# Image token tower with attention blocks, routed MoE and gated expert blocks

A Trainium2 kernel in raw Bass, and a series of changes to it. Each change is traced through the code, then its result is given.

The kernel embeds image patches and runs one linear-attention block, a mixture of shared and routed experts, and four softmax-attention expert blocks whose outputs are summed with per-image gates. Each attention block walks `ROUNDS`, a software pipeline over twelve (half, c, group) steps, with queries and keys of half 1 prepared in the `STAGE` and `PREPARE` rounds. PE fills two PSUM rings of four banks, `u_ring` (read mainly by `act`) and `w_ring` (read mainly by `dve`), counting fills on `u_full` and `d_full` and waiting for releases on `u_taken` and `d_taken`. `t1` and `t2` hold in turn queries and keys, centred values, squares and norm results, so their reuse rests on semaphores such as `dve_in`, `a_split` and `r_ready`. Every engine counts banks or increments for itself in program order, so all programs have to agree on the sequence.

## The inputs

The reference program's inputs, by name, type and shape:

~~~text
x: float32 [16, 3, 96, 96]
L0_tok_W1: float32 [768, 256]
L0_tok_b1: float32 [256]
L0_tok_W2: float32 [256, 256]
L0_tok_b2: float32 [256]
L0_attn_qkv_w: float32 [256, 768]
L0_attn_qkv_b: float32 [768]
L0_attn_out_w: float32 [256, 256]
L0_attn_out_b: float32 [256]
L0_attn_w1: float32 [256, 1024]
L0_attn_b1: float32 [1024]
L0_attn_w2: float32 [1024, 256]
L0_attn_b2: float32 [256]
L0_attn_g1: float32 [256]
L0_attn_be1: float32 [256]
L0_attn_g2: float32 [256]
L0_attn_be2: float32 [256]
L0_ffn_shared_up: float32 [2, 128, 256]
L0_ffn_shared_down: float32 [2, 256, 128]
L0_ffn_routed_up: float32 [16, 128, 256]
L0_ffn_routed_down: float32 [16, 256, 128]
L0_ffn_router_w: float32 [16, 256]
L1_attn_Wq: float32 [256, 256]
L1_attn_bq: float32 [256]
L1_attn_Wk: float32 [256, 256]
L1_attn_bk: float32 [256]
L1_attn_Wv: float32 [256, 256]
L1_attn_bv: float32 [256]
L1_attn_Wo: float32 [256, 256]
L1_attn_bo: float32 [256]
L1_ffn_in_proj_w: float32 [4, 768, 256]
L1_ffn_in_proj_b: float32 [4, 768]
L1_ffn_out_proj_w: float32 [4, 256, 256]
L1_ffn_out_proj_b: float32 [4, 256]
L1_ffn_ln1_w: float32 [4, 256]
L1_ffn_ln1_b: float32 [4, 256]
L1_ffn_lin1_w: float32 [4, 1024, 256]
L1_ffn_lin1_b: float32 [4, 1024]
L1_ffn_lin2_w: float32 [4, 256, 1024]
L1_ffn_lin2_b: float32 [4, 256]
L1_ffn_ln2_w: float32 [4, 256]
L1_ffn_ln2_b: float32 [4, 256]
L1_ffn_gate_w: float32 [4, 256]
L1_ffn_gate_b: float32 [4]
~~~

## The kernel

This version passes the check below. Parts that the changes do not touch are left out, as marked.

~~~python
from collections import Counter
from contextlib import ExitStack
import numpy as np
import concourse.bass as bass
from concourse import mybir
F32 = mybir.dt.float32
F32R = mybir.dt.float32r
ALU = mybir.AluOpType
ACT = mybir.ActivationFunctionType
AX = mybir.AxisListType
P = 128
D = 256
C = D // P
IMAGES = 16
TOK = 36
HALVES = 2
HI = IMAGES // HALVES
NT = HI * TOK
HD = 16
HC = P // HD
PATCH = 768
KP = PATCH // P
FF = 1024
ROUTED, SHARED, TOPK = 16, 2, 4
EXPERTS, TOP2 = 4, 2
LN_EPS = 1e-5
ATTN_EPS = 1e-6
GROUPS = [(0, 3), (3, 3), (6, 2)]
SLOTS = 3
PITCH = SLOTS * TOK
MARGIN = (SLOTS - 1) * TOK
PADDED = MARGIN + HI * PITCH
TILE = 512
RING = 5
STAGES = 2
RT = 96
RB = NT // RT
UB = 4
WB = 4
HID = 8
# ... lines 41 to 51 left out
TOK_TILES = (PATCH + D) * D // (P * TILE)
ATT_ALONE = 4 * D * D // (P * TILE)
BLOCK_TILES = ATT_ALONE + 2 * D * FF // (P * TILE)
MOE_TILES = SHARED + ROUTED
ATT_TILES = [TOK_TILES] + [TOK_TILES + BLOCK_TILES + MOE_TILES + ATT_ALONE + e * BLOCK_TILES for e in range(EXPERTS)]
K_MEAN = 0
K_BLOCK = K_MEAN + P
K_DELTA = K_BLOCK + PITCH
K_IDENT = K_DELTA + TOK
K_FIRST = K_IDENT + P
K_EYE8 = K_FIRST + RB * ROUTED
K_ONES = K_EYE8 + HI
K_SHAPE = K_ONES + P
# ... lines 65 to 75 left out
def build_tower(nc, patches, weights, biases, vbias, hbias, router, gate, gate_b, constants, out, mixed):
    bcol, nbias = bias_columns()
    tiles = weights.shape[1] // TILE
    with ExitStack() as ctx:
        def sb(name, shape, dt=F32):
            return ctx.enter_context(nc.sbuf_tensor(name, shape, dt))
        def sem(name):
            return ctx.enter_context(nc.semaphore(name))
        u_ring = [ctx.enter_context(nc.psum_tensor(f"u_ring{i}", [P, TILE], F32)) for i in range(UB)]
        w_ring = [ctx.enter_context(nc.psum_tensor(f"w_ring{i}", [P, TILE], F32)) for i in range(WB)]
# ... lines 86 to 132 left out
        with nc.sbuf_tensor("gb", [P, 2, NT], F32) as gb, \
                nc.sbuf_tensor("gth", [ROUTED, HALVES, NT], F32R) as gth, \
                nc.sbuf_tensor("gtl", [ROUTED, HALVES, NT], F32R) as gtl:
            pass
        qks = sb("qks", [P, C, 3, NT], F32R)
        with nc.sbuf_tensor("patch_raw", [P, HALVES, KP, NT], F32) as patch_raw, \
                nc.sbuf_tensor("patch_h", [P, HALVES, KP, NT], F32R) as patch_h, \
                nc.sbuf_tensor("patch_l", [P, HALVES, KP, NT], F32R) as patch_l:
            pass
        with nc.sbuf_tensor("head_products", [PITCH, 2, HD ** 3], F32) as head_products:
            pass
        qkx = sb("qkx", [P, HC, C, 3, NT], F32R)
        with nc.sbuf_tensor("av", [P, C, HC, NT], F32) as av:
# ... lines 146 to 186 left out
        out_ready = sem("out_ready")
        out_dma = sem("out_dma")
        flat = "p h c n -> p (h c n)"
        hb = xr[:].rearrange(flat)[:, 0:3 * D]
        hq = t2[0:PITCH].rearrange(flat)[:, 0:4 * D]
        hp = av[0:PITCH].rearrange("p c s n -> p (c s n)")[:, 0:HD ** 3]
        hv_p = head_products
        units = [(hv, g) for hv in range(HALVES) for g in range(len(GROUPS))]
        cube = [HD, HD, HD]
        SHARE = 6
        def value_products(u, heads):
            m, na = GROUPS[units[u][1]][1] * TOK, heads.stop - heads.start
            val = hq[0:m, D * (2 + u % 2):D * (3 + u % 2)].rearrange("p (b d) -> p d b", d=HD)
            shape = [m, na, HD, HD]
            return (hv_p[0:m, u % 2].rearrange("p (a d b) -> p a d b", a=HD, b=HD)[:, heads],
                    (h_s(u).rearrange("p (a b) -> p a b", b=HD)[:, heads].unsqueeze(2).to_broadcast(shape),
                     val.unsqueeze(1).to_broadcast(shape)))
        def h_s(u):
            return e_t[0:GROUPS[units[u][1]][1] * TOK, u % 2, 0:D]
        block = ctx.enter_context(nc.Block())
        def bc(name, i):
            return bias[:, bcol[name][0] + i:bcol[name][0] + i + 1]
        class Tally:
            def __init__(self, eng):
                self.eng, self.n = eng, Counter()
            def up(self, s, by=1):
                self.n[s.name] += by
                return s, by
            def more(self, s, by=1):
                self.n[s.name] += by
                self.eng.wait_ge(s, self.n[s.name])
            def own(self, s):
                self.eng.wait_ge(s, self.n[s.name])
            def room(self, s, used, size):
                if used >= size:
                    self.eng.wait_ge(s, used - size + 1)
        steps = [(hv, c, g) for hv in range(HALVES) for c in range(C) for g in range(len(GROUPS))]
        J, G = len(steps), len(GROUPS)
        ROUNDS = range(-2, J + 1)
        STAGE = {G - 3 + G * c: c for c in range(C)}
        PREPARE = {G - 2 + G * c: c for c in range(C)}
        N2_VAR = -1
        GATE_LOGITS = -2
        OUT_P = 2 * J // 3 + 1
        N1_VAR = OUT_P + 2
        FF_TILES = [("up", 0), ("up", 1), ("down", 0), ("up", 2), ("down", 1), ("down", 2), ("up", 3), ("down", 3)]
        LEAD, BETWEEN = 5, 3
        FF_REST = ([(1, i) for i in range(LEAD)]
                   + [(hv, i) for i in range(LEAD, len(FF_TILES)) for hv in range(HALVES)])
        FF_ORDER = [(0, i) for i in range(LEAD)] + FF_REST
        LATE = 2 * sum(way == "up" for way, _ in FF_TILES[BETWEEN:LEAD])
        made = [(hv, FF_TILES[i][1]) for hv, i in FF_ORDER if FF_TILES[i][0] == "up"]
        eaten = [(hv, FF_TILES[i][1]) for hv, i in FF_ORDER if FF_TILES[i][0] == "down"]
        aided = {blk: [i for i in range(ATT_TILES[blk] + ATT_ALONE + RING, ATT_TILES[blk] + BLOCK_TILES + RING - 1)
                       if i < tiles] for blk in range(1 + EXPERTS)}
        MOE_AHEAD, moe_tile = RING - 2, ATT_TILES[0] + BLOCK_TILES
        moe_aided = {e: moe_tile + e + MOE_AHEAD for e in range(1, MOE_TILES)}
        all_aided = list(range(STAGES)) + [i for blk in aided for i in aided[blk]] + list(moe_aided.values())
        EARLY = range(2, 1 + EXPERTS)
        def u_rounds(softmax, before, base):
            u, out = base + 2 * C, {}
            for j in ROUNDS:
                if 0 <= j + 1 < J:
                    u += 1
                    out["scores", steps[j + 1][:2]] = u
                u += softmax and 0 <= j < J
                if 0 <= j - 1 < J:
                    hv, c, g = steps[j - 1]
                    u += GROUPS[g][1]
                    out[hv, c] = u
                u += 2 * (j in STAGE) + HALVES * (before and j == N2_VAR) + (j == N1_VAR)
            return out, u + 2
        norm_u, ff_u = HALVES, HALVES * FF // P
# ... lines 260 to 268 left out
        def _(pool):
            def load(i):
                pool.dma_start(stage[:, i % STAGES], weights[:, TILE * i:TILE * (i + 1)]
                               ).then_inc(stage_dma[i % STAGES], 16)
            t = Tally(pool)
            def expand_v(c):
                for s in range(SLOTS):
                    r = slice(TOK * s, TOK * (s + 1))
                    g = sum(ni > s for _, ni in GROUPS)
                    to, come = (ap[:, 0:g].bitcast(F32).rearrange("p g (l d) -> p (g l) d", l=2)[:, :, P * c:P * (c + 1)]
                                for ap in (vm[r, s], vs[r]))
                    pool.dma_start(to, come).then_inc(v_dma[c], 16)
# ... lines 281 to 286 left out
            for i in range(tiles):
                if i == ATT_TILES[0] + 3:
                    pool.wait_ge(u_full, HALVES * C)
                    nc.gpsimd.memset(qkx[:].bitcast(F32), 0.0).then_inc(zeroed, 1)
                if i == ATT_TILES[1] - ATT_ALONE + RING:
                    for u, (hv, g) in enumerate(units):
# ... lines 293 to 297 left out
                        if mine == HD:
                            pool.wait_ge(h_mixed, 2 * u + 1)
                            nc.gpsimd.tensor_tensor(p4[..., 0:HD // 2], p4[..., 0:HD // 2], p4[..., HD // 2:],
                                                    ALU.add).then_inc(h_mixed, 1)
                    pool.wait_ge(ho_ready, len(units))
                    nc.gpsimd.memset(qkx[:].bitcast(F32).rearrange("p s c i n -> p (s c i n)")[:, 0:2 * HD ** 3], 0.0
                                     ).then_inc(zeroed, 1)
                if i in first_tile:
                    blk, part = first_tile[i]
                    if part == 0:
# ... lines 308 to 310 left out
                        t.more(v_split)
                        pool.wait_ge(u_taken, av_full[blk][0, 0])
                        expand_v(0)
                    else:
                        pool.wait_ge(u_taken, av_full[blk][0, 1])
                        expand_v(1)
                raw = stage[:, i % STAGES]
# ... lines 318 to 331 left out
        def _(sp):
# ... lines 333 to 336 left out
            for dst, src in ((kshape, constants), (bias, biases), (rt_raw, router), (gt, gate)):
                sp.dma_start(dst[:], src).then_inc(k_dma, 16)
            sp.dma_start(gtb[:], gate_b.partition_broadcast(P)).then_inc(k_dma, 16)
            sp.dma_start(patch_raw[:, 1], patches[1]).then_inc(patch_dma[1], 16)
            sp.dma_start(vb[:, 0], vbias[0].partition_broadcast(P)).then_inc(vb_dma, 16)
            for n in range(1 + EXPERTS):
# ... lines 343 to 357 left out
                def extract(blk, hv, c):
                    sp.wait_ge(u_taken, av_full[blk][hv, c])
                    for s in range(HC):
                        r = slice(HD * s, HD * (s + 1))
                        sp.dma_start(t1[r, hv, c], av[r, c, s]).then_inc(av_dma[hv][c], 16)
                if n == 1:
                    sp.wait_ge(zeroed, 4)
                def expand(c, scored=None):
                    t.more(qk_split)
                    if scored:
                        sp.wait_ge(u_taken, scored)
                    for s in range(HC):
                        r = slice(HD * s, HD * (s + 1))
                        sp.dma_start(qkx[r, s, c].bitcast(F32), qks[r, c].bitcast(F32)).then_inc(qk_dma[c], 16)
# ... lines 372 to 393 left out
        def _(pe):
            t = Tally(pe)
            n = Counter()
            def u_bank():
                t.room(u_taken, n["u"], UB)
                n["u"] += 1
                return u_ring[(n["u"] - 1) % UB]
            def d_bank():
                t.room(d_taken, n["d"], WB)
                n["d"] += 1
                return w_ring[(n["d"] - 1) % WB]
# ... lines 405 to 414 left out
            def tile(i):
                pe.wait_ge(w_ready, 2 * (n["tile"] + i + 1))
                return (n["tile"] + i) % RING
            def done(k):
                n["tile"] += k
                n["tiles_done"] += k
            def w(s, col, width=P):
                return wh[:, s, col:col + width], wl[:, s, col:col + width]
            def a(hv, k, cols=slice(0, NT)):
                return ah[:, hv, k, cols], al[:, hv, k, cols]
            def feature_mean(o, src, full):
                for k in range(C):
                    last = nc.tensor.matmul(o[:, 0:NT], kshape[:, K_MEAN:K_MEAN + P], src[:, k],
                                            start=(k == 0), stop=(k == C - 1))
                last.then_inc(full, 1)
            def mean(src, hv, added=None):
                if added:
                    pe.wait_ge(d_taken, added)
                else:
                    t.more(norm_in)
                feature_mean(d_bank(), src[:, hv], d_full)
            def variance(hv):
                t.more(squared)
                feature_mean(u_bank(), t2[:, hv], u_full)
            def norms(src, residual):
                ends = [n["d"] - C * (HALVES - 1 - hv) if residual else None for hv in range(HALVES)]
                for hv in range(HALVES):
                    mean(src, hv, ends[hv])
                for hv in range(HALVES):
                    variance(hv)
            def linear2(hv, s, bank, full):
                for m in range(2):
                    o = bank()[:, 0:NT]
                    for k in range(C):
                        last = product(o, w(s, P * (2 * m + k)), a(hv, k), k == 0, k == C - 1)
                    last.then_inc(full, 1)
                return last
            def prepare(hv, c, with_v=True, with_qk=True, ahead=0):
                if with_qk:
                    if c == 0:
                        t.more(a_split)
                    for i in range(2):
                        s, o = tile(ahead + i), u_bank()[:, 0:NT]
                        for k in range(C):
                            last = product(o, w(s, P * (C * c + k)), a(hv, k), k == 0, k == C - 1)
                        last.then_inc(u_full, 1)
                if c == 0 and with_v:
                    s = tile(2)
                    for i0, ni in GROUPS:
                        o = d_bank()[0:ni * TOK, 0:D]
                        for k in range(C):
                            last = product(o, a(hv, k, slice(TOK * i0, TOK * (i0 + ni))),
                                           w(s, D * k, D), k == 0, k == C - 1)
                        last.then_inc(d_full, 1)
# ... lines 469 to 476 left out
            def spread_gates():
                t.more(wx_ready)
                for hv in range(HALVES):
                    nc.tensor.matmul(d_bank()[:, 0:EXPERTS * HI], kshape[0:HI, K_ONES:K_ONES + P],
                                     wx[:, hv].rearrange("i e j -> i (e j)"), start=True, stop=True).then_inc(d_full, 1)
            def attention(blk):
                softmax, before = blk > 0, blk > 1
                first, xr_before = n["tile"], n["d"]
                scores = {}
                def out_proj(hv):
                    t.more(a_split)
                    n["tile"] = first + 3
                    linear2(hv, tile(0), d_bank, d_full)
                    n["tile"] = first
                    return n["d"]
                def images(step):
                    hv, c, g = step
                    i0, ni = GROUPS[g]
                    for i in range(ni):
                        at = PITCH * (i0 + i) + MARGIN - TOK * i
                        yield (slice(at, at + ni * TOK), slice(TOK * (i0 + i), TOK * (i0 + i + 1)),
                               i == 0, i == ni - 1)
                for c in range(C):
                    prepare(0, c, with_qk=c > 0 or blk not in EARLY)
                if before:
                    for hv in range(HALVES):
                        mean(xr, hv, xr_before - C * (HALVES - 1 - hv))
                for j in ROUNDS:
                    if j + 2 < J:
                        hv, c, g = steps[j + 2]
                        r = slice(0, GROUPS[g][1] * TOK)
                        if g == 0 and softmax:
                            t.more(pads_ready)
                            t.more(qk_dma[c], 16 * HC)
                        if softmax:
                            o = d_bank()[r, 0:HC * TOK]
                            for padded, own, start, stop in images(steps[j + 2]):
                                last = nc.tensor.matmul(o, qpad[:, c, padded], qkx[:, :, c, 2, own], start=start, stop=stop)
                            last.then_inc(d_full, 1)
                    if 0 <= j + 1 < J:
# ... lines 517 to 525 left out
                        if softmax:
                            t.more(mx_ready)
                            last = nc.tensor.matmul(o, block_w[r, r], mx[r, (j + 1) % 2], start=False, stop=True)
                        last.then_inc(u_full, 1)
                        scores[j + 1] = n["u"]
                    if 0 <= j < J:
                        r = slice(0, GROUPS[steps[j][2]][1] * TOK)
                        pe.wait_ge(u_taken, scores[j])
                        o = (u_bank() if softmax else d_bank())[r, 0:HC * TOK]
                        nc.tensor.matmul(o, kshape[r, K_BLOCK:K_BLOCK + r.stop], e_t[r, j % 2], start=True, stop=True
                                         ).then_inc(u_full if softmax else d_full, 1)
                    if 0 <= j - 1 < J:
                        hv, c, g = steps[j - 1]
# ... lines 539 to 543 left out
                        for i in range(ni):
                            o = u_bank()[:, 0:HC * TOK]
                            product(o, (vm[r, i, g, P * c:P * (c + 1)], vm[r, i, g, D + P * c:D + P * (c + 1)]),
                                    (eh[r, (j - 1) % 3], el[r, (j - 1) % 3]), True, True
                                    ).then_inc(u_full, 1)
                    if j in STAGE:
                        prepare(1, STAGE[j], with_v=False)
# ... lines 551 to 577 left out
                ff(0, 2)
                pe.wait_ge(d_taken, residual)
                feature_mean(u_bank(), xr[:, 1], u_full)
                if LEAD > BETWEEN:
# ... lines 582 to 592 left out
            def feed_forward():
                acc, before = {}, t.n[hid_ready.name]
                slots = {pair: 2 * k for k, pair in enumerate(made)}
                def fold(hv):
                    acc[hv] = [d_bank() for _ in range(C)]
                def tile_products(hv, i):
# ... lines 599 to 602 left out
                    else:
                        for b in range(2):
                            block = slots[hv, p] + b
                            pe.wait_ge(hid_ready, before + block + 1)
                            for m in range(C):
                                last = product(acc[hv][m][:, 0:NT], w(s, P * (2 * b + m)),
# ... lines 609 to 615 left out
                def end():
                    n["tile"] += len(FF_TILES)
                    n["hid"] += 2 * len(made)
                    t.up(hid_ready, 2 * len(made))
                return tile_products, fold, end
            def back(u):
                if u >= 0:
                    m = GROUPS[units[u][1]][1] * TOK
                    t.more(back_dma[u % 2], 16)
                    for c in range(C):
                        nc.tensor.transpose(d_bank()[:, 0:m], rs[0:m, u % 2, P * c:P * (c + 1)],
                                            kshape[0:m, K_IDENT:K_IDENT + m]).then_inc(d_full, 1)
            for hv in range(HALVES):
                t.more(patch_split)
                for m in range(C):
                    o = u_bank()[:, 0:NT]
                    for k in range(KP):
                        b = KP * m + k
                        s = tile(b // 4)
                        last = product(o, w(s, P * (b % 4)), (patch_h[:, hv, k], patch_l[:, hv, k]),
                                       k == 0, k == KP - 1)
                    last.then_inc(u_full, 1)
            done(3)
            s = tile(0)
            pe.wait_ge(k_ready, 1)
            for hv in range(HALVES):
                t.more(a_split)
# ... lines 643 to 667 left out
            E = SHARED + ROUTED
            for e in range(E + 1):
                if e < E:
                    s = tile(1 if e else 0)
                    for hv in range(HALVES):
                        o = u_bank()[:, 0:NT]
                        for k in range(C):
                            last = product(o, w(s, P * k), a(hv, k), k == 0, k == C - 1)
                        last.then_inc(u_full, 1)
                        if e >= SHARED:
                            if e == SHARED and hv == 0:
                                pe.wait_ge(d_taken, gates)
                            r = e - SHARED
                            o = u_bank()[:, 0:NT]
                            pick = eye_w[:, r:r + 1].to_broadcast([ROUTED, P])
                            nc.tensor.matmul(o, pick, gth[:, hv], start=True, stop=False)
                            nc.tensor.matmul(o, pick, gtl[:, hv], start=False, stop=True
                                             ).then_inc(u_full, 1)
                if e:
                    s = tile(0)
# ... lines 688 to 723 left out
        def _(act):
            t = Tally(act)
            n = Counter()
            def bank():
                t.more(u_full)
                n["u"] += 1
                return u_ring[(n["u"] - 1) % UB]
            def rsqrt(hv):
                o = bank()[:, 0:NT]
                nc.scalar.activation(rstd[:, hv], o, ACT.Ln, bias=eps_t[:, 0:1]).then_inc(*t.up(u_taken))
                t.own(u_taken)
                nc.scalar.activation(rstd[:, hv], rstd[:, hv], ACT.Exp, scale=-0.5).then_inc(*t.up(r_ready))
            def squares(hv, mean_taken=d_taken, _one=1):
                t.more(dve_in)
                for c, s in enumerate((mean_taken, squared)):
                    nc.scalar.activation(t2[:, hv, c], t1[:, hv, c], ACT.Square).then_inc(s, 1)
            def affine(hv, g, b):
                t.more(dve_in)
                for c in range(C):
                    last = nc.scalar.activation(ah[:, hv, c], t2[:, hv, c], ACT.Identity,
                                                scale=bc(g, c), bias=bc(b, c))
                last.then_inc(*t.up(act_out))
            def norms(g=None, b=None):
                for hv in range(HALVES):
                    squares(hv)
                for hv in range(HALVES):
                    rsqrt(hv)
# ... lines 751 to 753 left out
            def round_tile(i):
                t.more(aid_dma[i % STAGES], 16)
                if i >= RING:
                    act.wait_ge(w_used, i - RING + 1)
                nc.scalar.activation(wh[:, i % RING], stage[:, i % STAGES], ACT.Copy).then_inc(w_high, 1)
            def attention(blk, qk_bias, norm1, before, f, b1):
                softmax = blk > 0
                def prepare(hv, c, qk_bias=qk_bias):
                    for i, dst in ((0, t1), (1, t2)):
                        o = bank()[:, 0:NT]
                        nc.scalar.activation(dst[:, hv, c], o, ACT.Identity, bias=bc(qk_bias, 2 * i + c)
                                             ).then_inc(*t.up(u_taken))
                    if not softmax:
                        for _m in range(2):
                            t.more(dve_in)
                            nc.scalar.activation(xr[:, hv, c], xr[:, hv, c], ACT.Exp).then_inc(*t.up(act_out))
                for c in range(C):
                    if c or blk not in EARLY:
                        prepare(0, c)
                if blk in EARLY:
                    round_tile(aided[blk - 1][-1])
                for j in ROUNDS:
                    if j == N1_VAR:
                        squares(0)
                    if 0 <= j + 1 < J:
                        r = slice(0, GROUPS[steps[j + 1][2]][1] * TOK)
                        o = bank()[r, 0:HC * TOK]
                        t.room(ps_ready, n["e"], 2)
                        n["e"] += 1
                        score_f, sc = (ACT.Exp, HD ** -0.5) if softmax else (ACT.Identity, 1.0)
                        nc.scalar.activation(e_t[r, (j + 1) % 2], o, score_f, scale=sc).then_inc(*t.up(u_taken))
                    if softmax and 0 <= j < J:
                        r = slice(0, GROUPS[steps[j][2]][1] * TOK)
                        o = bank()[r, 0:HC * TOK]
                        nc.scalar.activation(rs[r, j % 2], o, ACT.Ln).then_inc(*t.up(u_taken))
                        t.own(u_taken)
                        nc.scalar.activation(rs[r, j % 2], rs[r, j % 2], ACT.Exp, scale=-1.0
                                             ).then_inc(*t.up(r_ready))
                    if 0 <= j - 1 < J:
                        hv, c, g = steps[j - 1]
                        i0, ni = GROUPS[g]
                        if g == 0:
                            if n["av", c]:
                                act.wait_ge(av_dma[1 - hv][c], 16 * HC * ((n["av", c] + 1) // 2))
                            n["av", c] += 1
                        for i in range(ni):
                            o = bank()[:, 0:HC * TOK].rearrange("p (s q) -> p s q", q=TOK)
                            at = TOK * (i0 + i)
                            nc.scalar.activation(av[:, c, :, at:at + TOK], o, ACT.Copy
                                                 ).then_inc(*t.up(u_taken))
                    if before and j == N2_VAR - 1:
                        for hv in range(HALVES):
                            squares(hv)
                    if blk == 1 and j == GATE_LOGITS + 1:
                        for hv in range(HALVES):
                            t.more(dve_in)
                            nc.scalar.activation(ge[:, hv], gl[:, hv], ACT.Exp).then_inc(*t.up(act_out))
                    if j in STAGE:
                        prepare(1, STAGE[j])
                    if before and j == N2_VAR:
                        for hv in range(HALVES):
                            rsqrt(hv)
                    if j == N1_VAR:
                        rsqrt(0)
                affine(0, *norm1)
                todo = [bc(b1, 2 * p + m) for _, p in made for m in range(2)]
                def hiddens(k):
                    for _ in range(k):
                        hidden(f, todo.pop(0))
                hiddens(4)
                n["u"] += 1
                t.up(u_full)
                squares(1, *t.up(u_taken))
                hiddens(LATE)
                if not softmax:
                    nc.scalar.preload_act_table_set("natural_log_exp_and_others")
                rsqrt(1)
                affine(1, *norm1)
                high = [i for i in aided[blk]]
                for blocks_first, free in ((4, 1), (2, 2), (2, 1), (2, 1)):
                    hiddens(blocks_first)
                    for i in high[:free]:
                        round_tile(i)
                    high = high[free:]
                if blk + 1 in EARLY:
                    prepare(0, 0, f"e{blk}_qk_b")
                for i in high[:-1] if blk + 1 in EARLY else high:
                    round_tile(i)
            def hidden(f, b):
                o = bank()[:, 0:NT]
                t.room(hid_ready, n["hf"], 2)
                nc.scalar.activation(hf[:, n["hf"] % 2], o, f, **({"bias": b} if b is not None else {})
                                     ).then_inc(*t.up(u_taken))
                n["hf"] += 1
            for i in range(STAGES):
                round_tile(i)
            act.wait_ge(k_ready, 1)
            for hv in range(HALVES):
                for m in range(C):
                    o = bank()[:, 0:NT]
                    nc.scalar.activation(t1[:, hv, m], o, ACT.Silu, bias=bc("tok_b1", m)).then_inc(*t.up(u_taken))
            nc.scalar.preload_act_table_set("natural_log_exp_and_others")
            norms()
# ... lines 857 to 863 left out
            for e in range(SHARED + ROUTED):
                for hv in range(HALVES):
                    hidden(ACT.Gelu, None)
                    if e >= SHARED:
                        o = bank()[:, 0:NT]
                        nc.scalar.activation(gb[:, n["gb"] % 2], o, ACT.Copy).then_inc(*t.up(u_taken))
                        n["gb"] += 1
                if e in moe_aided:
# ... lines 872 to 882 left out
        def _(dve):
# ... lines 884 to 886 left out
            def step(ins):
                ins.then_inc(*t.up(dve_step))
                t.own(dve_step)
            def tell(ins, s):
                ins.then_inc(*t.up(s))
                t.own(s)
            def banks(k=1):
                n["u"] += k
            def taken():
                n["u"] += 1
                dve.wait_ge(u_taken, n["u"])
            def bank():
                t.more(d_full)
                n["d"] += 1
                return w_ring[(n["d"] - 1) % WB]
            def take(ins):
                ins.then_inc(*t.up(d_taken))
                t.own(d_taken)
            def split(src, hv):
                step(v.tensor_copy(ah[:, hv], src))
                tell(v.tensor_tensor(al[:, hv], src, ah[:, hv].bitcast(F32), ALU.subtract), a_split)
            def affine(dst, hv, g, b):
                for c in range(C):
                    step(v.tensor_scalar(dst[:, hv, c], t2[:, hv, c], bc(g, c), bc(b, c), ALU.mult, ALU.add))
            def low(src, hv, g, b):
                affine(src, hv, g, b)
                t.more(act_out)
                tell(v.tensor_tensor(al[:, hv], src[:, hv], ah[:, hv].bitcast(F32), ALU.subtract), a_split)
            def center(src, hv, from_u=False):
                if from_u:
                    n["u"] += 1
                    dve.wait_ge(u_full, n["u"])
                    o = u_ring[(n["u"] - 1) % UB][:, 0:NT]
                else:
                    o = bank()[:, 0:NT]
                    t.up(d_taken)
                tell(v.tensor_tensor(t1[:, hv], src[:, hv], o.unsqueeze(1).to_broadcast([P, C, NT]), ALU.subtract),
                     dve_in)
            def normal(dst, hv, s=None):
                t.more(r_ready)
                ins = v.tensor_tensor(dst[:, hv], t1[:, hv], rstd[:, hv].unsqueeze(1).to_broadcast([P, C, NT]), ALU.mult)
                if s is not None:
                    tell(ins, s)
                else:
                    step(ins)
            def norms(src, dst, g=None, b=None, last=False, then=None):
                for hv in range(HALVES):
                    center(src, hv)
# ... lines 935 to 937 left out
                if g:
                    for hv in range(HALVES):
                        (affine if last else low)(dst, hv, g, b)
            def residual(dst, src, b, halves=range(HALVES)):
                for hv in halves:
                    for c in range(C):
                        o = bank()[:, 0:NT]
                        if b:
                            take(v.scalar_tensor_tensor(dst[:, hv, c], o, bc(b, c), src[:, hv, c], ALU.add, ALU.add))
                        else:
                            take(v.tensor_tensor(dst[:, hv, c], o, src[:, hv, c], ALU.add))
            def gated(e, hv):
                for c in range(C):
                    step(v.tensor_tensor(by_image(rstd[:])[:, c], by_image(xr[:, hv])[:, c],
                                         wimg[:, hv, e].unsqueeze(2).to_broadcast([P, HI, TOK]), ALU.mult))
                last = v.tensor_tensor(h[:, hv], h[:, hv], rstd[:], ALU.add)
                if e == EXPERTS - 1:
                    tell(last, out_ready)
                else:
                    step(last)
            def images(ap):
                return ap[:, :, MARGIN:PADDED].rearrange("p c (i w) -> p c i w", w=PITCH)[:, :, :, 0:TOK]
            def by_image(ap):
                return ap.rearrange("p c (i q) -> p c i q", q=TOK)
            def image_gates(stage):
                for hv in range(HALVES):
                    if stage == 0:
                        step(v.tensor_reduce(xm[:, hv], by_image(x[:, hv]), AX.X, ALU.add))
                        ins = v.tensor_scalar(xm[:, hv], xm[:, hv], 1.0 / TOK, None, ALU.mult)
                        if hv:
                            tell(ins, xm_ready)
                        else:
                            step(ins)
                    if stage == 1:
                        step(v.memset(lg1[:, hv], -3e38))
                        take(v.tensor_tensor(lg1[:, hv, 0:EXPERTS], bank()[0:HI, 0:EXPERTS], gtb[0:HI], ALU.add))
                        step(v.max(top1[:, hv], lg1[:, hv]))
                        tell(v.tensor_scalar(gl[:, hv], lg1[:, hv, 0:EXPERTS], top1[:, hv, 0:1], None, ALU.subtract),
                             dve_in)
                    if stage == 2:
                        t.more(act_out)
                        ex, total = ge[:, hv], sel_n[0:HI, 0:1]
                        step(v.tensor_reduce(total, ex, AX.X, ALU.add))
                        step(v.reciprocal(total, total))
                        step(v.tensor_scalar(ex, ex, total, None, ALU.mult))
                        keep = select(lg1[:, hv, 0:EXPERTS], top1[:, hv:hv + 1, TOP2 - 1:TOP2],
                                      kshape[0:HI, K_FIRST:K_FIRST + EXPERTS], TOP2, HI, 1, EXPERTS,
                                      sm[0:HI, 0:2 * EXPERTS].rearrange("p (a n) -> p a n", a=2))
                        step(v.tensor_tensor(keep, keep, ex, ALU.mult))
                        ins = v.tensor_tensor(wx[:, hv], keep.unsqueeze(2).to_broadcast([HI, EXPERTS, HI]),
                                              kshape[0:HI, K_EYE8:K_EYE8 + HI].unsqueeze(1)
                                              .to_broadcast([HI, EXPERTS, HI]), ALU.mult)
                        if hv:
                            tell(ins, wx_ready)
                        else:
                            step(ins)
                    if stage == 3:
                        o = bank()[:, 0:EXPERTS * HI].rearrange("p (e i) -> p e i", i=HI)
                        take(v.tensor_copy(wimg[:, hv], o))
            def attention(softmax, src, blk, res, out_b, norm_dst, norm1):
                before = blk > 1
                def prepare(hv, c, with_v=True, with_qk=True):
                    if with_qk:
                        stage_qk(hv, c)
                        pad_qk(hv, c)
                    if with_v and c == 0:
                        prepare_v(hv)
                def stage_qk(hv, c):
                    banks(2)
                    dve.wait_ge(u_taken, n["u"])
                    q, k, ex = t1[:, hv, c], t2[:, hv, c], xr[:, hv, c]
                    if not softmax:
                        for m in (q, k):
                            tell(v.tensor_scalar(ex, m, 0.0, None, ALU.min), dve_in)
                            t.more(act_out)
                            step(v.scalar_tensor_tensor(m, m, 0.0, ex, ALU.max, ALU.add))
                    if n["att", c]:
                        dve.wait_ge(qk_dma[c], 16 * HC * n["att", c])
                    n["att", c] += 1
                    step(v.tensor_copy(qks[:, c, 0], q))
                    step(v.tensor_copy(qks[:, c, 2], k))
                    tell(v.tensor_tensor(qks[:, c, 1], q, qks[:, c, 0].bitcast(F32), ALU.subtract), qk_split)
# ... lines 1020 to 1039 left out
                        if g < len(GROUPS) - 1:
                            step(last)
                    tell(last, v_split)
                def own_products(hv):
                    for c in range(C):
                        t.more(av_dma[hv][c], 16 * HC)
                    split(t1[:, hv], hv)
                if softmax and blk not in EARLY:
                    split(src[:, 0], 0)
                for c in range(C):
                    prepare(0, c, with_qk=c > 0 or blk not in EARLY)
                for j in ROUNDS:
                    if blk == 1 and 0 <= j - GATE_LOGITS < 4:
                        image_gates(j - GATE_LOGITS)
                    if before and j == N2_VAR - 1:
                        for hv in range(HALVES):
                            center(xr, hv)
                    if before and j == N2_VAR + 1:
                        for hv in range(HALVES):
                            normal(t2, hv)
                            affine(xr, hv, f"e{blk - 2}_g2", f"e{blk - 2}_be2")
                    if before and j == N2_VAR + 2:
                        for hv in range(HALVES):
                            gated(blk - 2, hv)
                    if j == OUT_P:
                        own_products(0)
                    if j == OUT_P + 1:
                        residual(xr, res, out_b, [0])
                    if j == N1_VAR:
                        center(xr, 0)
                    if j == N1_VAR + 1:
                        normal(t2, 0, dve_in)
                    if softmax and j + 2 < J:
                        m = GROUPS[steps[j + 2][2]][1] * TOK
                        lim = shift[0:m, j % 2]
                        o = bank()[0:m, 0:HC * TOK].rearrange("p (s k) -> p s k", k=TOK)
                        v.tensor_reduce(lim, o, AX.X, ALU.max, negate=True).then_inc(*t.up(d_taken))
                    banks(0 <= j + 1 < J)
                    scores_u = n["u"]
# ... lines 1079 to 1093 left out
                                        lim.unsqueeze(2).to_broadcast([m, HC, TOK]), ALU.mult
                                        ).then_inc(*t.up(mx_ready))
                    if 0 <= j < J:
                        t.own(dve_step)
                        step(v.tensor_copy(eh[r, j % 3], e_t[r, i]))
                        tell(v.tensor_tensor(el[r, j % 3], e_t[r, i], eh[r, j % 3].bitcast(F32), ALU.subtract), ps_ready)
                    if 0 <= j - 1 < J:
                        banks(GROUPS[steps[j - 1][2]][1])
                    if j in STAGE:
                        if softmax and STAGE[j] == 0:
                            split(src[:, 1], 1)
                        stage_qk(1, STAGE[j])
                    if j in PREPARE:
                        dve.wait_ge(u_taken, scores_u)
                        pad_qk(1, PREPARE[j])
                        prepare(1, PREPARE[j], with_qk=False)
                    if before and j == N2_VAR:
                        banks(HALVES)
                    if j == N1_VAR:
                        banks()
                low(norm_dst, 0, *norm1)
                first, blocks = n["hid"], iter(range(2 * len(made)))
                def hiddens(k):
                    for _ in range(k):
                        b = next(blocks)
                        used = first - 1 if b < HID else first + 2 * eaten.index(made[(b - HID) // 2]) + b % 2
                        hidden(False, b % HID, used)
# ... lines 1121 to 1200 left out
            def heads_back(u):
                if u >= 0:
                    hv, g = units[u]
                    i0, ni = GROUPS[g]
                    for c in range(C):
                        take(v.tensor_copy(t1[:, hv, c, TOK * i0:TOK * (i0 + ni)], bank()[:, 0:ni * TOK]))
            def split_patches(hv):
                dve.wait_ge(patch_dma[hv], 16)
                step(v.tensor_copy(patch_h[:, hv], patch_raw[:, hv]))
                tell(v.tensor_tensor(patch_l[:, hv], patch_raw[:, hv], patch_h[:, hv].bitcast(F32), ALU.subtract),
                     patch_split)
# ... lines 1212 to 1220 left out
            for hv in range(HALVES):
                banks(C)
                dve.wait_ge(u_taken, n["u"])
                split(t1[:, hv], hv)
            for hv in range(HALVES):
# ... lines 1226 to 1284 left out
def blocks(w, order):
    k, m = w.shape[0] // P, w.shape[1] // P
    b = w.reshape(k, P, m, P)
    return b.transpose((1, 2, 0, 3) if order == "mk" else (1, 0, 2, 3)).reshape(P, -1)
def expert_pairs(w1, w2):
    a, b = blocks(w1, "mk"), blocks(w2, "km")
    order = [(a, 0), (a, 1), (b, 0), (a, 2), (b, 1), (b, 2), (a, 3), (b, 3)]
    return [m[:, TILE * p:TILE * (p + 1)] for m, p in order]
def attention_weights(wq, wk, wv, wo):
    return [blocks(wq, "mk"), blocks(wk, "mk"), blocks(wv, "km"), blocks(wo, "mk")]
def kernel(**inputs):
# ... lines 1296 to 1340 left out
    args = [nc.dram_tensor(k, v.shape, mybir.dt.from_np(v.dtype), kind="ExternalInput").ap()
            for k, v in arrays.items()]
    out = nc.dram_tensor("out", (HALVES, P, C, NT), F32, kind="ExternalOutput").ap()
    mixed = nc.dram_tensor("mixed", (IMAGES, HD, TOK, HD), F32, kind="Internal").ap()
# ... lines 1345 to 1348 left out
def blocks_narrow(w):
    return w.reshape(C, P, -1).transpose(1, 0, 2).reshape(P, -1)
~~~

## The check

Each version is built for the chip and then run in the instruction-level simulator with its race detector on. The run must end, and the outputs must be finite and agree with the reference within bounds. A version can fail by a data race (a PSUM bank conflict among them), a semaphore race, a deadlock, NaN or inf, wrong values, a read of memory that it has not written, or a refusal by the build. The simulator fills memory that was never written with NaN and refuses most reads of bytes that still belong to an earlier tile.

## Change 1, to the kernel above

~~~diff
--- before.py
+++ after.py
@@ -225,6 +225,7 @@
         ROUNDS = range(-2, J + 1)
         STAGE = {G - 3 + G * c: c for c in range(C)}
         PREPARE = {G - 2 + G * c: c for c in range(C)}
+        X_SPLIT = -2
         N2_VAR = -1
         GATE_LOGITS = -2
         OUT_P = 2 * J // 3 + 1
@@ -244,7 +245,7 @@
         all_aided = list(range(STAGES)) + [i for blk in aided for i in aided[blk]] + list(moe_aided.values())
         EARLY = range(2, 1 + EXPERTS)
         def u_rounds(softmax, before, base):
-            u, out = base + 2 * C, {}
+            u, out = base + 2 * C + HALVES * before, {}
             for j in ROUNDS:
                 if 0 <= j + 1 < J:
                     u += 1
@@ -496,11 +497,15 @@
                         at = PITCH * (i0 + i) + MARGIN - TOK * i
                         yield (slice(at, at + ni * TOK), slice(TOK * (i0 + i), TOK * (i0 + i + 1)),
                                i == 0, i == ni - 1)
-                for c in range(C):
-                    prepare(0, c, with_qk=c > 0 or blk not in EARLY)
+                if blk not in EARLY:
+                    prepare(0, 0)
+                prepare(0, 1)
                 if before:
                     for hv in range(HALVES):
-                        mean(xr, hv, xr_before - C * (HALVES - 1 - hv))
+                        pe.wait_ge(d_taken, xr_before - C * (HALVES - 1 - hv))
+                        feature_mean(u_bank(), xr[:, hv], u_full)
+                if blk in EARLY:
+                    prepare(0, 0, with_qk=False)
                 for j in ROUNDS:
                     if j + 2 < J:
                         hv, c, g = steps[j + 2]
@@ -770,6 +775,11 @@
                 for c in range(C):
                     if c or blk not in EARLY:
                         prepare(0, c)
+                if before:
+                    for hv in range(HALVES):
+                        n["u"] += 1
+                        t.up(u_full)
+                        squares(hv, *t.up(u_taken))
                 if blk in EARLY:
                     round_tile(aided[blk - 1][-1])
                 for j in ROUNDS:
@@ -801,9 +811,6 @@
                             at = TOK * (i0 + i)
                             nc.scalar.activation(av[:, c, :, at:at + TOK], o, ACT.Copy
                                                  ).then_inc(*t.up(u_taken))
-                    if before and j == N2_VAR - 1:
-                        for hv in range(HALVES):
-                            squares(hv)
                     if blk == 1 and j == GATE_LOGITS + 1:
                         for hv in range(HALVES):
                             t.more(dve_in)
@@ -1046,14 +1053,19 @@
                     split(t1[:, hv], hv)
                 if softmax and blk not in EARLY:
                     split(src[:, 0], 0)
-                for c in range(C):
-                    prepare(0, c, with_qk=c > 0 or blk not in EARLY)
+                if blk not in EARLY:
+                    prepare(0, 0)
+                prepare(0, 1)
+                if before:
+                    for hv in range(HALVES):
+                        center(xr, hv, from_u=True)
+                if blk in EARLY:
+                    prepare(0, 0, with_qk=False)
                 for j in ROUNDS:
                     if blk == 1 and 0 <= j - GATE_LOGITS < 4:
                         image_gates(j - GATE_LOGITS)
-                    if before and j == N2_VAR - 1:
-                        for hv in range(HALVES):
-                            center(xr, hv)
+                    if softmax and j == X_SPLIT:
+                        split(src[:, 1], 1)
                     if before and j == N2_VAR + 1:
                         for hv in range(HALVES):
                             normal(t2, hv)
@@ -1100,8 +1112,6 @@
                     if 0 <= j - 1 < J:
                         banks(GROUPS[steps[j - 1][2]][1])
                     if j in STAGE:
-                        if softmax and STAGE[j] == 0:
-                            split(src[:, 1], 1)
                         stage_qk(1, STAGE[j])
                     if j in PREPARE:
                         dve.wait_ge(u_taken, scores_u)
~~~

The change moves the second norm's two means of `xr` into `u_ring`, runs `center` and `squares` before the rounds, and splits `src[:, 1]` in round `X_SPLIT`. Two things are to be checked: whether PE, `act`, `dve` and `u_rounds` count the `u_ring` banks in one order, and whether `act`'s `prepare(1, 0)` writes `t1` and `t2` only after `dve`'s `normal` and `affine` are done with them.

In the blocks with `before` true, PE opens two `u_ring` banks in `prepare(0, 1)` and then two in `feature_mean(u_bank(), xr[:, hv], u_full)`. `act` takes two in `prepare(0, c)` and steps `n["u"]` twice beside `squares`. `dve` counts `banks(2)` in `stage_qk` and one in each `center(xr, hv, from_u=True)`, and `u_rounds` starts `HALVES` higher. The four counts agree.

With `N2_VAR = -1`, `dve` runs `normal(t2, 1)`, which reads `t1[:, 1]`, in round 0. `split(src[:, 1], 1)` now raises `a_split` in round -2. PE's `prepare(1, 0)` in round 0 waits for that `a_split`, and the `mx_ready` its scores need is raised by `dve` in round -1.

`act` then writes `t1[:, 1, 0]` on `u_full` alone; its `t.room(ps_ready, n["e"], 2)` in that round reaches back only to the previous block. Nothing orders this write after the read in `normal(t2, 1)`. The write of `t2[:, 1, 0]`, equally unordered against `affine`, comes after it.

Verdict: it fails with a data race.

Result: the version failed with a data race.

~~~text
RaceCondition: Single-core race (core 0)
WRITE(t1) without proper synchronization with prior op READ(t1) which is DVE instruction #686, but this WRITE is only synchronized with DVE instructions through #682.
Prior Instruction I-9365 : DVE TensorTensor wait:S[r_ready]>=28 out=[dt.float32@t2_set+576:[[1152, 128], [1, 576]]] in=[dt.float32@t1_set+576:[[1152, 128], [1, 576]], dt.float32@rstd_set+288:[[576, 128], [0, 2], [1, 288]]] op=AluOpType.mult  update:S[dve_step]++1
Current Instruction I-6837 : ACT Activation wait:S[u_full]>=248 out=[dt.float32@t1_set+576:[[1152, 128], [1, 288]]] in=[dt.float32@u_ring3_set:[[512, 128], [1, 288]], dt.float32@bias_set+54:[[126, 128], [1, 1]], 1, 0] func=ActivationFunctionType.Identity  update:S[u_taken]++1
~~~

## Change 2, to the kernel above

~~~diff
--- before.py
+++ after.py
@@ -1061,6 +1061,8 @@
                     if before and j == N2_VAR + 2:
                         for hv in range(HALVES):
                             gated(blk - 2, hv)
+                    if softmax and STAGE.get(j) == 0:
+                        split(src[:, 1], 1)
                     if j == OUT_P:
                         own_products(0)
                     if j == OUT_P + 1:
@@ -1100,8 +1102,6 @@
                     if 0 <= j - 1 < J:
                         banks(GROUPS[steps[j - 1][2]][1])
                     if j in STAGE:
-                        if softmax and STAGE[j] == 0:
-                            split(src[:, 1], 1)
                         stage_qk(1, STAGE[j])
                     if j in PREPARE:
                         dve.wait_ge(u_taken, scores_u)
~~~

The change moves `split(src[:, 1], 1)` from the `STAGE` branch late in its round to a place nearer the top, after the `normal` and `gated` branches. Two things are to be checked: whether every matmul reading the old `ah[:, 1]` and `al[:, 1]` has ended by then, and whether `dve` has finished with `t1[:, 1, 0]` and `t2[:, 1, 0]` before the `a_split` increment lets `prepare(1, 0)` refill them.

`STAGE` maps round 0 to `c` 0, so the split stays in round 0. Ahead of the rounds `stage_qk(0, 1)` has waited at `dve.wait_ge(u_taken, n["u"])`, so `act` has read what PE's `prepare(0, 1)` produced. PE issues those products after every matmul of the preceding feed-forward or, in block 1, of the output projection (`l1_out_b`) before it, and the Trainium skill's page "TensorE: Matmul & The Clock Gate" states that matmuls complete in program order. The readers of the old `ah[:, 1]` and `al[:, 1]` have therefore ended. `prepare(0, c)` reads only `a(0, k)`, and `prepare(1, 0)` stands behind `t.more(a_split)`.

`N2_VAR + 1` is 0, so `normal(t2, hv)`, reading `t1`, and `affine`, reading `t2`, run in this same round above the new line. Each goes through `step`, which waits for its own completion. `split` raises `a_split` after them, PE fills the two banks after `a_split`, and `act` writes `t1[:, 1, 0]` and `t2[:, 1, 0]` after `u_full`. The increment keeps its place in the `a_split` sequence, so PE's count is unchanged.

Verdict: it passes the check.

Result: the version passed the check.

## Change 3, on top of change 2

This one passes the check and is taken as given; a later change starts from it.

~~~diff
--- before.py
+++ after.py
@@ -193,7 +193,7 @@
         hv_p = head_products
         units = [(hv, g) for hv in range(HALVES) for g in range(len(GROUPS))]
         cube = [HD, HD, HD]
-        SHARE = 6
+        SHARE = 4
         def value_products(u, heads):
             m, na = GROUPS[units[u][1]][1] * TOK, heads.stop - heads.start
             val = hq[0:m, D * (2 + u % 2):D * (3 + u % 2)].rearrange("p (b d) -> p d b", d=HD)
@@ -733,7 +733,7 @@
                 nc.scalar.activation(rstd[:, hv], o, ACT.Ln, bias=eps_t[:, 0:1]).then_inc(*t.up(u_taken))
                 t.own(u_taken)
                 nc.scalar.activation(rstd[:, hv], rstd[:, hv], ACT.Exp, scale=-0.5).then_inc(*t.up(r_ready))
-            def squares(hv, mean_taken=d_taken, _one=1):
+            def squares(hv, mean_taken=d_taken):
                 t.more(dve_in)
                 for c, s in enumerate((mean_taken, squared)):
                     nc.scalar.activation(t2[:, hv, c], t1[:, hv, c], ACT.Square).then_inc(s, 1)
@@ -823,7 +823,7 @@
                 hiddens(4)
                 n["u"] += 1
                 t.up(u_full)
-                squares(1, *t.up(u_taken))
+                squares(1, t.up(u_taken)[0])
                 hiddens(LATE)
                 if not softmax:
                     nc.scalar.preload_act_table_set("natural_log_exp_and_others")
@@ -948,9 +948,9 @@
                             take(v.tensor_tensor(dst[:, hv, c], o, src[:, hv, c], ALU.add))
             def gated(e, hv):
                 for c in range(C):
-                    step(v.tensor_tensor(by_image(rstd[:])[:, c], by_image(xr[:, hv])[:, c],
+                    step(v.tensor_tensor(by_image(t1[:, hv])[:, c], by_image(xr[:, hv])[:, c],
                                          wimg[:, hv, e].unsqueeze(2).to_broadcast([P, HI, TOK]), ALU.mult))
-                last = v.tensor_tensor(h[:, hv], h[:, hv], rstd[:], ALU.add)
+                last = v.tensor_tensor(h[:, hv], h[:, hv], t1[:, hv], ALU.add)
                 if e == EXPERTS - 1:
                     tell(last, out_ready)
                 else:
~~~

## Change 4, to the kernel above

~~~diff
--- before.py
+++ after.py
@@ -225,7 +225,7 @@
         ROUNDS = range(-2, J + 1)
         STAGE = {G - 3 + G * c: c for c in range(C)}
         PREPARE = {G - 2 + G * c: c for c in range(C)}
-        N2_VAR = -1
+        N2_VAR = -2
         GATE_LOGITS = -2
         OUT_P = 2 * J // 3 + 1
         N1_VAR = OUT_P + 2
@@ -496,11 +496,14 @@
                         at = PITCH * (i0 + i) + MARGIN - TOK * i
                         yield (slice(at, at + ni * TOK), slice(TOK * (i0 + i), TOK * (i0 + i + 1)),
                                i == 0, i == ni - 1)
-                for c in range(C):
-                    prepare(0, c, with_qk=c > 0 or blk not in EARLY)
+                if blk not in EARLY:
+                    prepare(0, 0)
+                prepare(0, 1)
                 if before:
                     for hv in range(HALVES):
                         mean(xr, hv, xr_before - C * (HALVES - 1 - hv))
+                if blk in EARLY:
+                    prepare(0, 0, with_qk=False)
                 for j in ROUNDS:
                     if j + 2 < J:
                         hv, c, g = steps[j + 2]
@@ -770,6 +773,9 @@
                 for c in range(C):
                     if c or blk not in EARLY:
                         prepare(0, c)
+                if before:
+                    for hv in range(HALVES):
+                        squares(hv)
                 if blk in EARLY:
                     round_tile(aided[blk - 1][-1])
                 for j in ROUNDS:
@@ -801,9 +807,6 @@
                             at = TOK * (i0 + i)
                             nc.scalar.activation(av[:, c, :, at:at + TOK], o, ACT.Copy
                                                  ).then_inc(*t.up(u_taken))
-                    if before and j == N2_VAR - 1:
-                        for hv in range(HALVES):
-                            squares(hv)
                     if blk == 1 and j == GATE_LOGITS + 1:
                         for hv in range(HALVES):
                             t.more(dve_in)
@@ -1046,14 +1049,17 @@
                     split(t1[:, hv], hv)
                 if softmax and blk not in EARLY:
                     split(src[:, 0], 0)
-                for c in range(C):
-                    prepare(0, c, with_qk=c > 0 or blk not in EARLY)
+                if blk not in EARLY:
+                    prepare(0, 0)
+                prepare(0, 1)
+                if before:
+                    for hv in range(HALVES):
+                        center(xr, hv)
+                if blk in EARLY:
+                    prepare(0, 0, with_qk=False)
                 for j in ROUNDS:
                     if blk == 1 and 0 <= j - GATE_LOGITS < 4:
                         image_gates(j - GATE_LOGITS)
-                    if before and j == N2_VAR - 1:
-                        for hv in range(HALVES):
-                            center(xr, hv)
                     if before and j == N2_VAR + 1:
                         for hv in range(HALVES):
                             normal(t2, hv)
~~~

The change sets `N2_VAR` to -2 and moves the second norm's means, `center` and `squares` between `prepare(0, 1)` and the value products, ahead of the rounds. Two things are to be checked: whether `dve` takes the `w_ring` banks of the means and value products in the order PE fills them, and whether `t1` and `t2` are free of pending query and key reads when `center` and `squares` overwrite them.

PE fills `w_ring` with two `mean` banks and then three value banks from `prepare(0, 0, with_qk=False)`; `dve` calls `center` twice and then prepares the values, so the order agrees. `stage_qk(0, 1)` and `pad_qk(0, 1)` precede `center` in `dve`'s program, and `squares` waits for `center`'s `dve_in`, so queries and keys are read first.

The releases are another matter. Let n banks precede the means: the means are n+1 and n+2, the value groups n+3 to n+5. With `WB` 4, `t.room` makes PE wait for `d_taken` >= n+1 before it claims n+5. The increment meant is `act`'s, from the first `Square` of `squares(0)`; `center` only counts it with `t.up(d_taken)`.

Bank n+3 is released on the same semaphore by `dve`, which needs `d_full` for that bank and waits neither for `squares` nor for PE's wait. Two engines' unordered increments can therefore meet one threshold. Both `center` reads are complete by then, so a chip would lose no data, but the semaphore rule is broken.

Verdict: it fails with a semaphore race.

Result: the version failed with a semaphore race.

~~~text
SemaphoreRace: DVE (I-9325) increments semaphore 116:d_taken from 116 to 117 and is not ordered after PE (I-3679)'s wait for it >= 115, which can be met by Activation (I-6810) (incremented it to 115) and also by this update: on hardware the wait may pass after either.
~~~

## Change 5, on top of change 3

~~~diff
--- before.py
+++ after.py
@@ -829,7 +829,7 @@
                     nc.scalar.preload_act_table_set("natural_log_exp_and_others")
                 rsqrt(1)
                 affine(1, *norm1)
-                high = [i for i in aided[blk]]
+                high = aided[blk]
                 for blocks_first, free in ((4, 1), (2, 2), (2, 1), (2, 1)):
                     hiddens(blocks_first)
                     for i in high[:free]:
@@ -948,9 +948,9 @@
                             take(v.tensor_tensor(dst[:, hv, c], o, src[:, hv, c], ALU.add))
             def gated(e, hv):
                 for c in range(C):
-                    step(v.tensor_tensor(by_image(t1[:, hv])[:, c], by_image(xr[:, hv])[:, c],
+                    step(v.tensor_tensor(by_image(rstd[:])[:, c], by_image(xr[:, hv])[:, c],
                                          wimg[:, hv, e].unsqueeze(2).to_broadcast([P, HI, TOK]), ALU.mult))
-                last = v.tensor_tensor(h[:, hv], h[:, hv], t1[:, hv], ALU.add)
+                last = v.tensor_tensor(h[:, hv], h[:, hv], rstd[:], ALU.add)
                 if e == EXPERTS - 1:
                     tell(last, out_ready)
                 else:
~~~

The change binds `high` to `aided[blk]` itself instead of a copy, and returns the product scratch of `gated` from `t1[:, hv]` to `rstd`. Two things are to be checked: whether the list in `aided[blk]` stays intact for its later uses, and whether `rstd` has no value still to be read by `normal`, and no concurrent write by `rsqrt`, when `gated` overwrites it.

`aided[blk]` holds at most seven tile indices. The loop reads `high[:free]` and then executes `high = high[free:]`, which builds a new list and rebinds the name; `high[:-1]` is likewise a new list. No element of `aided[blk]` is removed, so `round_tile(aided[blk - 1][-1])` in the next block still finds its last tile.

With `N2_VAR = -1`, `act` runs both `rsqrt` calls in round -1. In round 0 `dve` runs `normal(t2, 0)` and `normal(t2, 1)`, each waiting for `r_ready` and then, through `step`, for its own end. `gated` follows in round 1, after both reads of `rstd`. Its products for `c` 0 and 1 fill `rstd[:, 0]` and `rstd[:, 1]`, and the addition into `h[:, hv]` completes before the next half overwrites them.

`act`'s next `rsqrt(0)` stands in round `N1_VAR`, 11. Its variance needs `squared` from `squares(0)`, which waits for the `dve_in` of `center(xr, 0)` in `dve`'s round 11. That write therefore follows `gated`. The calls for the last expert stand in lines left out; there the scratch is again the one of the first kernel, which passes.

Verdict: it passes the check.

Result: the version passed the check.

## Change 6, to the kernel above

~~~diff
--- before.py
+++ after.py
@@ -225,7 +225,7 @@
         ROUNDS = range(-2, J + 1)
         STAGE = {G - 3 + G * c: c for c in range(C)}
         PREPARE = {G - 2 + G * c: c for c in range(C)}
-        N2_VAR = -1
+        N2_VAR = -2
         GATE_LOGITS = -2
         OUT_P = 2 * J // 3 + 1
         N1_VAR = OUT_P + 2
@@ -496,11 +496,14 @@
                         at = PITCH * (i0 + i) + MARGIN - TOK * i
                         yield (slice(at, at + ni * TOK), slice(TOK * (i0 + i), TOK * (i0 + i + 1)),
                                i == 0, i == ni - 1)
-                for c in range(C):
-                    prepare(0, c, with_qk=c > 0 or blk not in EARLY)
+                if blk not in EARLY:
+                    prepare(0, 0)
+                prepare(0, 1)
                 if before:
                     for hv in range(HALVES):
                         mean(xr, hv, xr_before - C * (HALVES - 1 - hv))
+                if blk in EARLY:
+                    prepare(0, 0, with_qk=False)
                 for j in ROUNDS:
                     if j + 2 < J:
                         hv, c, g = steps[j + 2]
@@ -770,6 +773,9 @@
                 for c in range(C):
                     if c or blk not in EARLY:
                         prepare(0, c)
+                if before:
+                    for hv in range(HALVES):
+                        squares(hv)
                 if blk in EARLY:
                     round_tile(aided[blk - 1][-1])
                 for j in ROUNDS:
@@ -801,9 +807,6 @@
                             at = TOK * (i0 + i)
                             nc.scalar.activation(av[:, c, :, at:at + TOK], o, ACT.Copy
                                                  ).then_inc(*t.up(u_taken))
-                    if before and j == N2_VAR - 1:
-                        for hv in range(HALVES):
-                            squares(hv)
                     if blk == 1 and j == GATE_LOGITS + 1:
                         for hv in range(HALVES):
                             t.more(dve_in)
@@ -1046,14 +1049,14 @@
                     split(t1[:, hv], hv)
                 if softmax and blk not in EARLY:
                     split(src[:, 0], 0)
+                if before:
+                    for hv in range(HALVES):
+                        center(xr, hv)
                 for c in range(C):
                     prepare(0, c, with_qk=c > 0 or blk not in EARLY)
                 for j in ROUNDS:
                     if blk == 1 and 0 <= j - GATE_LOGITS < 4:
                         image_gates(j - GATE_LOGITS)
-                    if before and j == N2_VAR - 1:
-                        for hv in range(HALVES):
-                            center(xr, hv)
                     if before and j == N2_VAR + 1:
                         for hv in range(HALVES):
                             normal(t2, hv)
~~~

The change sets `N2_VAR` to -2, issues the second norm's means and `squares` before the rounds, and puts `dve`'s `center` calls ahead of its `prepare(0, c)` loop. Two things are to be checked: whether `dve` takes `w_ring` banks in the order PE fills them, and whether `stage_qk(0, 1)` finds the queries and keys that `act` wrote in `t1` and `t2`.

PE fills `w_ring` with `mean(xr, 0)`, `mean(xr, 1)` and then the three value groups of `prepare(0, 0, with_qk=False)`. `dve` takes two banks in `center` and the value banks in `prepare(0, 0, with_qk=False)` afterwards, so the ring order agrees.

`act`'s `prepare(0, 1)` writes queries to `t1[:, 0, 1]` and keys to `t2[:, 0, 1]`, each after `u_full`. `center(xr, 0)` writes the whole of `t1[:, 0]` and waits only for `d_full` of the first mean. PE issues that mean after the query and key products, but `d_full` tells of PE alone and not of `act`'s copies. The wait that covers the copies, `dve.wait_ge(u_taken, n["u"])`, is in `stage_qk(0, 1)`, now later in `dve`'s program.

So `act` and `dve` both write `t1[:, 0, 1]` with no order between them, and `stage_qk(0, 1)` may copy centred values as queries. `squares(0)` can also overwrite the keys in `t2[:, 0, 1]` before they are read; it waits for `center`'s `dve_in`, so the conflict on `t1` is met first.

Verdict: it fails with a data race.

Result: the version failed with a data race.

~~~text
RaceCondition: Single-core race (core 0)
WRITE(t1) without proper synchronization with prior op WRITE(t1) which is Activation instruction #353, but this WRITE is only synchronized with Activation instructions through #351.
Prior Instruction I-6806 : ACT Activation wait:S[u_full]>=239 out=[dt.float32@t1_set+288:[[1152, 128], [1, 288]]] in=[dt.float32@u_ring2_set:[[512, 128], [1, 288]], dt.float32@bias_set+55:[[126, 128], [1, 1]], 1, 0] func=ActivationFunctionType.Identity  update:S[u_taken]++1
Current Instruction I-9304 : DVE TensorTensor wait:S[d_full]>=115 out=[dt.float32@t1_set:[[1152, 128], [1, 576]]] in=[dt.float32@xr_set:[[1152, 128], [1, 576]], dt.float32@w_ring2_set:[[512, 128], [0, 2], [1, 288]]] op=AluOpType.subtract  update:S[dve_in]++1
~~~

## Change 7, to the kernel above

~~~diff
--- before.py
+++ after.py
@@ -225,7 +225,7 @@
         ROUNDS = range(-2, J + 1)
         STAGE = {G - 3 + G * c: c for c in range(C)}
         PREPARE = {G - 2 + G * c: c for c in range(C)}
-        N2_VAR = -1
+        N2_VAR = -2
         GATE_LOGITS = -2
         OUT_P = 2 * J // 3 + 1
         N1_VAR = OUT_P + 2
@@ -244,7 +244,7 @@
         all_aided = list(range(STAGES)) + [i for blk in aided for i in aided[blk]] + list(moe_aided.values())
         EARLY = range(2, 1 + EXPERTS)
         def u_rounds(softmax, before, base):
-            u, out = base + 2 * C, {}
+            u, out = base + 2 * C + HALVES * before, {}
             for j in ROUNDS:
                 if 0 <= j + 1 < J:
                     u += 1
@@ -496,11 +496,15 @@
                         at = PITCH * (i0 + i) + MARGIN - TOK * i
                         yield (slice(at, at + ni * TOK), slice(TOK * (i0 + i), TOK * (i0 + i + 1)),
                                i == 0, i == ni - 1)
-                for c in range(C):
-                    prepare(0, c, with_qk=c > 0 or blk not in EARLY)
+                if blk not in EARLY:
+                    prepare(0, 0)
+                prepare(0, 1)
                 if before:
                     for hv in range(HALVES):
-                        mean(xr, hv, xr_before - C * (HALVES - 1 - hv))
+                        pe.wait_ge(d_taken, xr_before - C * (HALVES - 1 - hv))
+                        feature_mean(u_bank(), xr[:, hv], u_full)
+                if blk in EARLY:
+                    prepare(0, 0, with_qk=False)
                 for j in ROUNDS:
                     if j + 2 < J:
                         hv, c, g = steps[j + 2]
@@ -770,6 +774,11 @@
                 for c in range(C):
                     if c or blk not in EARLY:
                         prepare(0, c)
+                if before:
+                    for hv in range(HALVES):
+                        n["u"] += 1
+                        t.up(u_full)
+                        squares(hv, *t.up(u_taken))
                 if blk in EARLY:
                     round_tile(aided[blk - 1][-1])
                 for j in ROUNDS:
@@ -801,9 +810,6 @@
                             at = TOK * (i0 + i)
                             nc.scalar.activation(av[:, c, :, at:at + TOK], o, ACT.Copy
                                                  ).then_inc(*t.up(u_taken))
-                    if before and j == N2_VAR - 1:
-                        for hv in range(HALVES):
-                            squares(hv)
                     if blk == 1 and j == GATE_LOGITS + 1:
                         for hv in range(HALVES):
                             t.more(dve_in)
@@ -1046,14 +1052,17 @@
                     split(t1[:, hv], hv)
                 if softmax and blk not in EARLY:
                     split(src[:, 0], 0)
-                for c in range(C):
-                    prepare(0, c, with_qk=c > 0 or blk not in EARLY)
+                if blk not in EARLY:
+                    prepare(0, 0)
+                prepare(0, 1)
+                if before:
+                    for hv in range(HALVES):
+                        center(xr, hv, from_u=True)
+                if blk in EARLY:
+                    prepare(0, 0, with_qk=False)
                 for j in ROUNDS:
                     if blk == 1 and 0 <= j - GATE_LOGITS < 4:
                         image_gates(j - GATE_LOGITS)
-                    if before and j == N2_VAR - 1:
-                        for hv in range(HALVES):
-                            center(xr, hv)
                     if before and j == N2_VAR + 1:
                         for hv in range(HALVES):
                             normal(t2, hv)
~~~

The change sets `N2_VAR` to -2, moves the second norm's means from `w_ring` to `u_ring`, and runs `center` and `squares` before the rounds. Two things are to be checked: whether PE, `act`, `dve` and `u_rounds` count the added `u_ring` banks at the same points, and whether `stage_qk` and `pad_qk` have finished with `t1` and `t2` before `center` and `squares` overwrite them.

After `prepare(0, 1)` has opened two `u_ring` banks, PE opens two more for the means. `act` takes the same two in `prepare(0, c)`, then steps `n["u"]` and `t.up(u_full)` once per half. `dve` counts `banks(2)` and then one per `center(xr, hv, from_u=True)`, and `u_rounds` adds `HALVES * before` to its start. In round -2 the branches for `j + 1`, `j` and `j - 1` are all out of range, so the two variances are the only `u_ring` banks there; `act` takes them in `rsqrt` and `dve` in `banks(HALVES)`. Each mean bank is released on `u_taken` by `act`'s first `Square`, behind `dve_in`, so after `center` has read it.

`stage_qk(0, 1)` waits for `u_taken` before reading `t1` and `t2`, and `pad_qk(0, 1)` follows it; both precede `center` in `dve`'s program, and each ends in `tell`, which waits for its own increment. `squares` writes `t2` only after `center`'s `dve_in`. Then `normal` and `affine` run in round -1, before round 0's `split(src[:, 1], 1)` raises `a_split` for `prepare(1, 0)`.

Verdict: it passes the check.

Result: the version passed the check.

## Change 8, on top of change 7

~~~diff
--- before.py
+++ after.py
@@ -225,7 +225,7 @@
         ROUNDS = range(-2, J + 1)
         STAGE = {G - 3 + G * c: c for c in range(C)}
         PREPARE = {G - 2 + G * c: c for c in range(C)}
-        N2_VAR = -2
+        N2_VAR = -1
         GATE_LOGITS = -2
         OUT_P = 2 * J // 3 + 1
         N1_VAR = OUT_P + 2
@@ -1070,6 +1070,8 @@
                     if before and j == N2_VAR + 2:
                         for hv in range(HALVES):
                             gated(blk - 2, hv)
+                    if softmax and STAGE.get(j) == 0:
+                        split(src[:, 1], 1)
                     if j == OUT_P:
                         own_products(0)
                     if j == OUT_P + 1:
@@ -1109,8 +1111,6 @@
                     if 0 <= j - 1 < J:
                         banks(GROUPS[steps[j - 1][2]][1])
                     if j in STAGE:
-                        if softmax and STAGE[j] == 0:
-                            split(src[:, 1], 1)
                         stage_qk(1, STAGE[j])
                     if j in PREPARE:
                         dve.wait_ge(u_taken, scores_u)
~~~

The change sets `N2_VAR` back to -1 and moves `split(src[:, 1], 1)` to a place before the `own_products` branch of its round. Two things are to be checked: whether the variances and the scores occupy `u_ring` in one order on PE, `act` and `dve`, and whether `normal` and `affine` finish with `t1[:, 1]` and `t2[:, 1]` before `a_split` lets `prepare(1, 0)` write there.

The means keep their two `u_ring` banks ahead of the rounds on PE, `act`, `dve` and in `u_rounds`. With `N2_VAR` -1, `act` in round -1 takes the bank of step 0's scores in its `0 <= j + 1 < J` branch and the two variances in `rsqrt` at the end of the round. `dve` counts `banks(0 <= j + 1 < J)` and later `banks(HALVES)`, and `u_rounds` adds one and then `HALVES`. -1 is also the value in the kernel printed first, whose PE rounds are not edited, so PE keeps that same sequence of scores and then variances.

`N2_VAR + 1` is 0. In round 0 `dve` runs `normal(t2, 1)`, reading `t1[:, 1]`, and `affine`, reading `t2[:, 1]`. Each passes through `step`, which waits for its own end. `STAGE.get(j) == 0` holds in that same round, below them, so `split` raises `a_split` afterwards. PE's `prepare(1, 0)` waits for `a_split`, and `act` writes `t1[:, 1, 0]` and `t2[:, 1, 0]` only after PE's `u_full`.

Verdict: it passes the check.

Result: the version passed the check.

## Change 9, on top of change 7

~~~diff
--- before.py
+++ after.py
@@ -810,12 +810,15 @@
                             at = TOK * (i0 + i)
                             nc.scalar.activation(av[:, c, :, at:at + TOK], o, ACT.Copy
                                                  ).then_inc(*t.up(u_taken))
+                    if before and j == N2_VAR - 1:
+                        for hv in range(HALVES):
+                            squares(hv)
                     if blk == 1 and j == GATE_LOGITS + 1:
                         for hv in range(HALVES):
                             t.more(dve_in)
                             nc.scalar.activation(ge[:, hv], gl[:, hv], ACT.Exp).then_inc(*t.up(act_out))
-                    if j in STAGE:
-                        prepare(1, STAGE[j])
+                    if j in PREPARE:
+                        prepare(1, PREPARE[j])
                     if before and j == N2_VAR:
                         for hv in range(HALVES):
                             rsqrt(hv)
~~~

The change adds a `squares` pair to `act`'s rounds at `N2_VAR - 1` and moves `act`'s `prepare(1, c)` from the `STAGE` rounds to the `PREPARE` rounds. Two things are to be checked: whether every `squares` call that executes has a matching `dve_in` increment from `center`, and whether `act` takes the query and key banks of `u_ring` in the position where PE fills them.

`N2_VAR - 1` is -3 and `ROUNDS` starts at -2, so the added `squares` pair never executes. The two `squares` calls ahead of the rounds match the two `center` calls, one `dve_in` each.

`STAGE` is {0: 0, 3: 1} and `PREPARE` is {1: 0, 4: 1}. In block 0, let b `u_ring` banks be open through step 1's scores. PE in round 0 opens b+1 and b+2 for `prepare(1, 0)`, and in round 1 b+3 for scores and b+4 to b+6 for values. `act` now takes b+1 as scores, b+2 to b+4 as values, and b+5 and b+6 as query and key.

`dve` still runs `stage_qk(1, 0)` in round 0 and waits for `u_taken` >= b+2. `act`'s first copy into `av` meets that count. `dve` then reads `t1[:, 1, 0]` in its `ALU.min`, while `act`'s later write there waits only for `u_full` >= b+5. Nothing orders that write after the read. The misassigned banks also give wrong values, but outputs are compared only at the end.

Verdict: it fails with a data race.

Result: the version failed with a data race.

~~~text
RaceCondition: Single-core race (core 0)
WRITE(t1) without proper synchronization with prior op READ(t1) which is DVE instruction #65, but this WRITE is only synchronized with DVE instructions through #64.
Prior Instruction I-7779 : DVE TensorScalarPtr wait:S[u_taken]>=16 out=[dt.float32@xr_set+576:[[1152, 128], [1, 288]]] in=[dt.float32@t1_set+576:[[1152, 128], [1, 288]], 0] op0=AluOpType.min reverse0=False op1=AluOpType.bypass reverse1=False apply_transpose=False is_tensor_scalar_addr=False is_scalar_tensor_tensor=False is_tensor_tensor_scan=False negate_second_output=False  update:S[dve_in]++1
[cut]
~~~
